# A change to a kernel

A Trainium2 kernel in raw Bass for eight cores. Each change is traced through the code before it is run; then its result is given, and at the end why.

## The inputs

From the reference program:

~~~python
kernel_name = 'mk_sandwich_d1_jaxref_2048_9138f5'
~~~

The reference program's inputs, by name, type and shape, before any split over the cores:

~~~text
L0_attn_hidden_states: float32 [4, 2048, 2048]
L0_attn_wq_a: float32 [2048, 64]
L0_attn_q_a_norm_w: float32 [64]
L0_attn_wq_b: float32 [64, 2048]
L0_attn_wkv_a: float32 [2048, 128]
L0_attn_kv_a_norm_w: float32 [64]
L0_attn_wkv_b: float32 [64, 2048]
L0_attn_wo: float32 [1024, 2048]
L0_ffn_W: float32 [2048, 2048]
L0_ffn_b: float32 [2048]
L0_ffn_lora_A: float32 [8, 16, 2048]
L0_ffn_lora_B: float32 [8, 2048, 16]
L0_ffn_gate_w: float32 [8, 2048]
L0_ffn_gate_b: float32 [8]
~~~

## The kernel

This version passes the check below. Parts that the changes do not touch are left out, as marked.

~~~python
import contextlib
import math
import numpy as np
import concourse.bass as bass
import concourse.mybir as mybir
from concourse.bass_utils import run_bass_kernel_spmd
F32 = mybir.dt.float32
BF16 = mybir.dt.bfloat16
AF = mybir.ActivationFunctionType
ALU = mybir.AluOpType
AX = mybir.AxisListType
D = 2048
SEQ = 2048
NB = 4
NH = 16
RT_F = 16
RT_O = 8
NQ = 1024
NU = 2 * NH * RT_F
W = 3
NG = -(-NU // W)
NE = 6
LAG = 2
NS = 2
NOB = 4
NX = 5
SCALE = 128.0 ** -0.5
EPS_LN = 1e-5
EPS_RMS = 1e-6
GR = 4
NXT = 6
NST = 4
NLN = 4
NPE = 8
X_USES = []
for _rt in range(RT_F):
    if _rt >= 2 * GR and _rt % GR == 0:
        X_USES += [("V", GR * (_rt // GR - 2) + i, half) for i in (2, 3) for half in (0, 1)]
    if _rt >= GR and _rt % GR == 1:
        X_USES.append(("R", _rt // GR - 1))
    if _rt >= GR and _rt % GR == 3:
        X_USES += [("V", GR * (_rt // GR - 1) + i, half) for i in (0, 1) for half in (0, 1)]
X_USES += [("V", RT_F - GR - 2 + i, half) for i in (0, 1) for half in (0, 1)]
X_USES.append(("R", RT_F // GR - 1))
N_XA = len(X_USES)
X_USES += [("V", RT_F - GR + i, half) for i in range(GR) for half in (0, 1)]
X_AT = {use: k for k, use in enumerate(X_USES)}
def _yarn_cos_sin(seq_len=SEQ, dim=64):
    ROPE_BASE, FACTOR = 10000.0, 40.0
    BETA_FAST, BETA_SLOW = 32.0, 1.0
    ORIG_MAX, MSCALE = 4096, 0.707
    def mscale(scale, m=1.0):
        if scale <= 1:
            return 1.0
        return 0.1 * m * math.log(scale) + 1.0
# ... lines 56 to 58 left out
    def corr_dim(num_rot):
        return dim * math.log(ORIG_MAX / (num_rot * 2 * math.pi)) / (2 * math.log(ROPE_BASE))
# ... lines 61 to 75 left out
_PERM = np.arange(64).reshape(32, 2).T.reshape(64).copy()
_PERM_ROT = _PERM[(np.arange(64) + 32) % 64].copy()
class Ev:
    def __init__(self, st, nc, name):
        self.sem = st.enter_context(nc.semaphore(name))
        self.n = 0
    def after(self, inst):
        inst.then_inc(self.sem, 1)
        self.n += 1
        return self.n
class Stretch:
    def __init__(self, nc, at, end):
        self.nc, self.at, self.end = nc, at, end
    def take(self, name, shape, dt=BF16):
        size = int(np.prod(shape[1:])) * (4 if dt == F32 else 2)
        t = self.nc.alloc_sbuf_tensor_at(name, shape, dt, offset=self.at)
        self.at += -(-size // 32) * 32
        assert self.at <= self.end, (name, self.at, self.end)
        return t
SB_LO, SB_HI = 16512, 229344
def build_full():
    nc = bass.Bass("TRN2", target_bir_lowering=False)
    def din(name, shape):
        return nc.dram_tensor(name, shape, F32, kind="ExternalInput").ap()
# ... lines 100 to 104 left out
    wqnt_d = din("wqnt", [64, NH * 64])
    wknt_d = din("wknt", [64, NH * 64])
# ... lines 107 to 116 left out
    out_d = nc.dram_tensor("out", [NQ, D], F32, kind="ExternalOutput").ap()
    with contextlib.ExitStack() as ST:
        E = ST.enter_context
        def sem(name):
            return E(nc.semaphore(name))
# ... lines 122 to 126 left out
        qnw_b = always.take("qnw_b", [64, 1], F32)
# ... lines 128 to 134 left out
        rqT = qmem.take("rqT", [128, NQ])
        wqbaug_b = qmem.take("wqbaug_b", [128, NH * 192 + 64])
# ... lines 137 to 141 left out
        QX = [amem.take(f"QX{i}", [128, 512]) for i in range(3)]
# ... lines 143 to 159 left out
        wqnt_b = one.take("wqnt_b", [64, NH * 64])
        wknt_b = one.take("wknt_b", [64, NH * 64])
# ... lines 162 to 164 left out
        rstd = [one.take(f"rstd{i}", [128, 1], F32) for i in range(NST)]
        nbias = [one.take(f"nbias{i}", [128, 1], F32) for i in range(NST)]
        xtmp = [one.take(f"xtmp{i}", [128, D], F32) for i in range(NXT)]
        lnb = [one.take(f"lnb{i}", [128, D]) for i in range(NLN)]
        slab = [one.take(f"slab{i}", [128, RT_F * 512]) for i in range(2)]
# ... lines 170 to 199 left out
        psP = [PS1.enter_context(nc.psum_tensor(f"psP{i}", [128, 1024], F32)) for i in range(2)]
        psA = PS1.enter_context(nc.psum_tensor("psA", [128, 512], F32))
        psB = PS1.enter_context(nc.psum_tensor("psB", [128, 512], F32))
        psX = [PS1.enter_context(nc.psum_tensor(f"psX{i}", [128, 512], F32)) for i in range(2)]
        PS1.close()
        PS2 = contextlib.ExitStack()
        psS = [PS2.enter_context(nc.psum_tensor(f"psS{i}", [128, W * 512], F32)) for i in range(NS)]
        psO = [PS2.enter_context(nc.psum_tensor(f"psO{i}", [128, 512], F32)) for i in range(2)]
        PS2.close()
        psW = E(nc.psum_tensor("psW", [128, 2048], F32))
        psF = E(nc.psum_tensor("psF", [128, 2048], F32))
        d_small, d_rope, d_wq = sem("d_small"), sem("d_rope"), sem("d_wq")
        d_wqk, d_wkvbv, d_ident = sem("d_wqk"), sem("d_wkvbv"), sem("d_ident")
# ... lines 213 to 218 left out
        d_last = sem("d_last")
        d_ob = [sem(f"d_ob{i}") for i in range(NOB)]
        p_eps, p_V1, p_blk = sem("p_eps"), sem("p_V1"), sem("p_blk")
        v_wq, v_stat, x_ln = sem("v_wq"), sem("v_stat"), sem("x_ln")
        a_lnrs, a_rstd, a_sq, a_lns, a_rs = sem("a_lnrs"), sem("a_rstd"), sem("a_sq"), sem("a_lns"), sem("a_rs")
        d_T = [sem(f"d_T{i}") for i in range(NLN)]
        t_T, a_slab = sem("t_T"), sem("a_slab")
        v_nb = sem("v_nb")
        t_PA, t_PB, t_X, x_X = sem("t_PA"), sem("t_PB"), sem("t_X"), sem("x_X")
        v_kp, v_ct, v_VL = sem("v_kp"), sem("v_ct"), sem("v_VL")
        p_row = sem("p_row")
        t_wqk, v_wqk, p_one = sem("t_wqk"), sem("v_wqk"), sem("p_one")
        t_S, t_O, t_Qa, t_Qb = sem("t_S"), sem("t_O"), sem("t_Qa"), sem("t_Qb")
        a_exp = sem("a_exp")
        v_qa, v_qx, v_ob = sem("v_qa"), sem("v_qx"), sem("v_ob")
# ... lines 234 to 238 left out
        t_F, v_mvf, a_rf, v_nbo, v_y, a_out = sem("t_F"), sem("v_mvf"), sem("a_rf"), sem("v_nbo"), sem("v_y"), sem("a_out")
        vs = Ev(ST, nc, "v_self")
        as_ = Ev(ST, nc, "a_self")
        blk = E(nc.Block())
        @blk.sync
        def _sync(sp):
            def load(rt):
                sp.dma_start(out=xtmp[rt % NXT][:, :],
                             in_=x_full[rt * 128:(rt + 1) * 128, :]).then_inc(d_x[rt % NXT], 16)
            for rt in range(NXT):
                load(rt)
            for dst, src in ((qnw_b, qnw_d), (kvnw_b, kvnw_d), (gateb_b, gateb_d)):
                sp.dma_start(out=dst[:, :], in_=src[:, :]).then_inc(d_small, 16)
            for rt in range(RT_F):
                sp.wait_ge(x_ln, rt + 1)
                if rt + NXT < RT_F:
                    load(rt + NXT)
                if rt >= NPE:
                    if rt >= 2 * GR:
                        sp.wait_ge(t_PB, rt // GR - 1)
                    sp.dma_start_transpose(
                        out=slab[rt // GR % 2][:, :].rearrange("p (t r) -> p t r", r=512)[
                            :, :, rt % GR * 128:(rt % GR + 1) * 128],
                        in_=lnb[rt % NLN][:, :]).then_inc(d_T[rt % NLN], 16)
            for pi in range(NH):
                c, p = divmod(pi, NH // 2)
                sp.wait_ge(v_ob, 2 * pi + 2)
                sp.dma_start_transpose(
                    out=woL[p][:, c * 512:(c + 1) * 512].rearrange("p (t r) -> p t r", r=128),
                    in_=Ob[pi % NOB][:, :]).then_inc(d_ob[pi % NOB], 16)
                if pi == NH - 2:
                    sp.wait_ge(v_qx, 2 * NH)
                    for q in range(2):
                        sp.dma_start(out=xr[q][:, :],
                                     in_=x_full[q * 128:(q + 1) * 128, :]).then_inc(d_xr[q], 16)
            sp.wait_ge(t_S, NG)
            sp.wait_ge(t_O, 2 * NH)
            for q in range(2, NX):
                sp.dma_start(out=xr[q][:, :],
                             in_=x_full[q * 128:(q + 1) * 128, :]).then_inc(d_xr[q], 16)
            def flip2(q):
                sp.wait_ge(v_ln2, q + 1)
                if q >= 2:
                    sp.wait_ge(t_F, 4 * (q - 1))
                sp.dma_start_transpose(out=lnT2[q % 2][:, :].rearrange("p (t r) -> p t r", r=128),
                                       in_=ln2b[q % 2][:, :]).then_inc(d_T2[q % 2], 16)
            flip2(0)
            flip2(1)
            for q in range(RT_O - 1):
                sp.wait_ge(a_out, q + 1)
                sp.dma_start(out=out_d[q * 128:(q + 1) * 128, :],
                             in_=xr[q % NX][:, :]).then_inc(d_out[q % NX], 16)
                if q + NX < RT_O:
                    sp.wait_ge(d_out[q % NX], 16 * (q // NX + 1))
                    sp.dma_start(out=xr[q % NX][:, :],
                                 in_=x_full[(q + NX) * 128:(q + NX + 1) * 128, :]).then_inc(d_xr[q % NX], 16)
                if q + 2 < RT_O:
                    flip2(q + 2)
            for c in range(4):
                sp.wait_ge(a_out, RT_O + c)
                sp.dma_start(out=out_d[(RT_O - 1) * 128:RT_O * 128, c * 512:(c + 1) * 512],
                             in_=xr[(RT_O - 1) % NX][:, c * 512:(c + 1) * 512]).then_inc(d_last, 16)
            for i in range(NX):
                sp.wait_ge(d_out[i], 16 * len(range(i, RT_O - 1, NX)))
            sp.wait_ge(d_last, 64)
        @blk.gpsimd
        def _pool(pl):
# ... lines 306 to 313 left out
            pl.wait_ge(p_blk, 3)
            pl.memset(rqT[64:128, :], 0.0).then_inc(p_one, 1)
            pl.wait_ge(p_one, 1)
            pl.memset(wqbaug_b[64:128, :], 0.0).then_inc(p_one, 1)
            pl.wait_ge(p_one, 2)
            pl.memset(wqbaug_b[0:64, NH * 192:], 0.0).then_inc(p_one, 1)
            pl.wait_ge(p_one, 3)
            pl.wait_ge(v_stat, 1)
            pl.dma_start(out=wqkva_b[:, :], in_=wqkva_d[:, :]).then_inc(d_wqkva, 16)
            pl.wait_ge(v_stat, 3)
            pl.dma_start(out=cosk_b[:, :], in_=cosk_d[:, :]).then_inc(d_rope, 16)
            pl.dma_start(out=sink_b[:, :], in_=sink_d[:, :]).then_inc(d_rope, 16)
            pl.dma_start(out=wkvbv_b[:, :], in_=wkvbv_d[:, :]).then_inc(d_wkvbv, 16)
            pl.wait_ge(v_stat, 5)
            pl.dma_start(out=wqbaug_b[0:64, 0:NH * 192], in_=wqbaug_d[:, :]).then_inc(d_wq, 16)
            pl.dma_start(out=wqnt_b[:, :], in_=wqnt_d[:, :]).then_inc(d_wqk, 16)
            pl.dma_start(out=wknt_b[:, :], in_=wknt_d[:, :]).then_inc(d_wqk, 16)
            for rt in range(RT_F):
                pl.memset(Vsb[rt][:, :].rearrange("p (h c) -> p h c", c=65)[:, :, 64:65],
                          1.0).then_inc(p_V1, 1)
# ... lines 334 to 336 left out
            pl.dma_start(out=brow_b[0:1, :], in_=brow_d[:, :]).then_inc(d_rows, 16)
            pl.wait_ge(t_PB, RT_F // GR)
            pl.dma_start(out=wo_b[:, :].rearrange("p (t c) -> p t c", c=D),
                         in_=wo_d.rearrange("(t p) c -> p t c", p=128)).then_inc(d_wo, 16)
# ... lines 341 to 345 left out
        @blk.tensor
        def _tensor(te):
            def transposes(rt):
                te.wait_ge(x_ln, rt + 1)
                for half in range(2):
                    if rt >= 1:
                        te.wait_ge(a_slab, 2 * rt - 1 + half)
                    for t in range(8):
                        tt = half * 8 + t
                        mm = te.matmul(psP[half][:, t * 128:(t + 1) * 128],
                                       lnb[rt % NLN][:, tt * 128:(tt + 1) * 128], ident_b[:, :],
                                       start=True, stop=True)
                    mm.then_inc(t_T, 1)
            def project_a(g):
                if g == 0:
                    te.wait_ge(d_wqkva, 16)
                for rt in range(GR * g, GR * (g + 1)):
                    if rt >= NPE:
                        te.wait_ge(d_T[rt % NLN], 16 * ((rt - NPE) // NLN + 1))
                if GR * g < NPE:
                    te.wait_ge(a_slab, 2 * min(GR * (g + 1), NPE))
                if g >= 1:
                    te.wait_ge(a_sq, g)
                    te.wait_ge(v_ct, g)
                for t in range(RT_F):
                    mm = te.matmul(psA[:, :], wqkva_b[:, t * 256:t * 256 + 128],
                                   slab[g % 2][:, t * 512:(t + 1) * 512], start=(t == 0),
                                   stop=(t == RT_F - 1), skip_group_check=True)
                mm.then_inc(t_PA, 1)
            def project_b(g):
                for t in range(RT_F):
                    mm = te.matmul(psB[:, :], wqkva_b[:, t * 256 + 128:(t + 1) * 256],
                                   slab[g % 2][:, t * 512:(t + 1) * 512], start=(t == 0),
                                   stop=(t == RT_F - 1), skip_group_check=True)
                mm.then_inc(t_PB, 1)
            def wait_x(k):
                if 2 <= k < N_XA + 2:
                    te.wait_ge(x_X, k - 1)
                elif k >= N_XA + 2:
                    te.wait_ge(v_VL, k - 1 - N_XA)
            def squares(g):
                k = X_AT["R", g]
                if g == 0:
                    te.wait_ge(p_blk, 3)
                te.wait_ge(a_sq, g + 1)
                wait_x(k)
                te.matmul(psX[k % 2][:, :], blk_f[:, :], sq[:, :], start=True,
                          stop=True).then_inc(t_X, 1)
            def values(rt):
                if rt == 0:
                    te.wait_ge(d_wkvbv, 16)
                te.wait_ge(v_ct, rt // GR + 1)
                for half in range(2):
                    k = X_AT["V", rt, half]
                    wait_x(k)
                    te.matmul(psX[k % 2][:, :], cT[0:64, rt * 128:(rt + 1) * 128],
                              wkvbv_b[:, half * 512:(half + 1) * 512], start=True,
                              stop=True).then_inc(t_X, 1)
            def merge_qk():
                te.wait_ge(d_wqk, 32)
                for h in range(NH):
                    mm = te.matmul(psP[0][0:64, h * 64:(h + 1) * 64], wqnt_b[:, h * 64:(h + 1) * 64],
                                   wknt_b[:, h * 64:(h + 1) * 64], start=True, stop=True)
                mm.then_inc(t_wqk, 1)
            def first_query(h, ps):
                te.matmul(ps[:, 0:512], wqbaug_b[:, h * 192:h * 192 + 128], rqT[:, 0:512],
                          start=True, stop=True).then_inc(t_Qa, 1)
                te.matmul(ps[:, 512:1024], wqbaug_b[:, h * 192 + 128:h * 192 + 256], rqT[:, 0:512],
                          start=True, stop=True).then_inc(t_Qb, 1)
            te.wait_ge(d_ident, 16)
            for rt in range(RT_F):
                g = rt // GR - 1
                if g >= 1 and rt % GR == 0:
                    values(GR * g - 2)
                    values(GR * g - 1)
                if g >= 0 and rt % GR == 0:
                    project_a(g)
                if rt < NPE:
                    transposes(rt)
                if g >= 0 and rt % GR == 0:
                    project_b(g)
                if g >= 0 and rt % GR == 1:
                    squares(g)
                if g >= 0 and rt % GR == 3:
                    values(GR * g)
                    values(GR * g + 1)
                if rt == NPE + 1:
                    te.wait_ge(a_slab, 2 * NPE)
                    merge_qk()
                if rt == NPE + 2:
                    te.wait_ge(v_wq, 1)
                    te.wait_ge(v_wqk, 1)
                    te.wait_ge(p_one, 3)
                    te.wait_ge(v_ct, 1)
                    first_query(0, psP[1])
                    first_query(1, psP[0])
            values(RT_F - GR - 2)
            values(RT_F - GR - 1)
            project_a(RT_F // GR - 1)
            project_b(RT_F // GR - 1)
            def query_a(i):
                c, h = divmod(i, NH)
                mm = te.matmul(psO[(i + 1) % 2][:, :], wqbaug_b[:, h * 192:h * 192 + 128],
                               rqT[:, c * 512:(c + 1) * 512], start=True, stop=True)
                if i >= 3:
                    mm._wait_ge(v_ob, i - 2)
                mm.then_inc(t_Qa, 1)
            def query_b(i):
                c, h = divmod(i, NH)
                te.matmul(psO[(i + 1) % 2][:, :], wqbaug_b[:, h * 192 + 128:h * 192 + 256],
                          rqT[:, c * 512:(c + 1) * 512], start=True,
                          stop=True).then_inc(t_Qb, 1)._wait_ge(v_qa, i + 1)
            def scores(e):
                for j, u in enumerate(range(e * W, min((e + 1) * W, NU))):
                    i, kt = divmod(u, RT_F)
                    if kt == 0:
                        te.wait_ge(v_qx, i + 1)
                    mm = te.matmul(psS[e % NS][:, j * 512:(j + 1) * 512],
                                   cT[:, kt * 128:(kt + 1) * 128], QX[i % 3][:, :],
                                   start=True, stop=True)
                    if j == 0 and e >= NS:
                        mm._wait_ge(a_exp, e - NS + 1)
                mm.then_inc(t_S, 1)
            def attend(e):
                for j, u in enumerate(range(e * W, min((e + 1) * W, NU))):
                    i, kt = divmod(u, RT_F)
                    h = i % NH
                    if kt == 0:
                        if i == 0:
                            te.wait_ge(v_VL, 2 * GR)
                        elif i + 1 < 2 * NH:
                            te.wait_ge(v_qx, i + 2)
                        else:
                            te.wait_ge(v_ob, i - 1)
# ... lines 480 to 484 left out
                    if kt == RT_F - 1:
                        mm.then_inc(t_O, 1)
                    if kt == 4 and i + 2 < 2 * NH:
                        query_a(i + 2)
# ... lines 489 to 510 left out
            def project_part(q, ps, c, pairs):
                for p in pairs:
                    mm = te.matmul(ps[:, c * 512:(c + 1) * 512], woL[p][:, q * 128:(q + 1) * 128],
                                   wo_b[:, p * D + c * 512:p * D + (c + 1) * 512],
                                   start=(p == 0), stop=(p == 7), skip_group_check=True)
                return mm
            def project_out(q, ps):
                for c in range(4):
                    project_part(q, ps, c, range(8)).then_inc(t_W, 1)
            def gate(q):
                te.wait_ge(d_T2[q % 2], 16 * (q // 2 + 1))
                te.wait_ge(v_x1, q + 1)
                for t in range(RT_F):
                    mm = te.matmul(psW[:, 0:136], lnT2[q % 2][:, t * 128:(t + 1) * 128],
                                   agw_b[:, t * 136:(t + 1) * 136], start=(t == 0),
                                   stop=(t == RT_F - 1), skip_group_check=True)
                mm.then_inc(t_A, 1)
            def feed(q, c):
                for t in range(RT_F):
                    if q == 0 and c == 0:
                        te.wait_ge(d_wt[t], 16)
                    te.matmul(psF[:, c * 512:(c + 1) * 512], lnT2[q % 2][:, t * 128:(t + 1) * 128],
                              Wt_sb[t][:, c * 512:(c + 1) * 512], start=(t == 0), stop=False,
                              skip_group_check=True)
            def flip_xa(q):
                te.wait_ge(v_xaw, q + 1)
                te.matmul(psF[:, 1536:1664], xaw[q % 2][:, :], ident_b[:, :], start=True,
                          stop=True).then_inc(t_XT, 1)
            def feed_end(q, c):
                te.matmul(psF[:, c * 512:(c + 1) * 512], xaT[q % 2][:, :],
                          bcat_b[:, c * 512:(c + 1) * 512], start=False, stop=False,
                          skip_group_check=True)
                te.matmul(psF[:, c * 512:(c + 1) * 512], ones_b[:, :],
                          brow_b[:, c * 512:(c + 1) * 512], start=False, stop=True,
                          skip_group_check=True).then_inc(t_F, 1)
            te.wait_ge(d_wo, 16)
            for i in range(NOB):
# ... lines 548 to 578 left out
        def _scalar(ac):
            def inv_std(rt):
                i2 = rt % NST
                ac.wait_ge(v_stat, rt + 1)
                if rt >= NST:
                    ac.wait_ge(x_ln, rt - NST + 1)
                ac.activation(rstd[i2][:, :], mv[i2][:, 1:2], AF.Ln,
                              bias=eps_b[:, 0:1]).then_inc(a_lnrs, 1)
                ac.wait_ge(a_lnrs, rt + 1)
                ac.activation(rstd[i2][:, :], rstd[i2][:, :], AF.Exp,
                              scale=-0.5).then_inc(a_rstd, 1)
            def slab_out(rt):
                for half in range(2):
                    ac.wait_ge(t_T, 2 * rt + half + 1)
                    if rt >= 2 * GR and half == 0:
                        ac.wait_ge(t_PB, rt // GR - 1)
                    ac.activation(
                        slab[rt // GR % 2][:, :].rearrange("p (t r) -> p t r", r=512)[
                            :, half * 8:(half + 1) * 8, rt % GR * 128:(rt % GR + 1) * 128],
                        psP[half][:, :].rearrange("p (t r) -> p t r", r=128),
                        AF.Identity).then_inc(a_slab, 1)
            def norm(rt):
                i2 = rt % NST
                ac.wait_ge(v_nb, rt - NPE + 1)
                if rt - NLN >= NPE:
                    ac.wait_ge(d_T[rt % NLN], 16 * ((rt - NPE) // NLN))
                else:
                    ac.wait_ge(t_T, 2 * (rt - NLN + 1))
                ac.activation(lnb[rt % NLN][:, :], xtmp[rt % NXT][:, :], AF.Identity,
                              bias=nbias[i2][:, 0:1], scale=rstd[i2][:, 0:1]).then_inc(x_ln, 1)
            def square(g):
                own = g < RT_O // GR
                ac.wait_ge(t_PA, g + 1)
                if g >= 1:
                    ac.wait_ge(t_X, X_AT["R", g - 1] + 1)
                mm = ac.activation(sq[0:64, :], psA[0:64, :], AF.Square)
                if own:
                    ac.wait_ge(t_PB, g + 1)
                    mm = ac.activation(sq[64:128, :], psB[0:64, :], AF.Square)
                mm.then_inc(a_sq, 1)
            def inv_rms(g):
                k = X_AT["R", g]
                n = 128 if g < RT_O // GR else 64
                ac.wait_ge(t_X, k + 1)
                if g >= 1:
                    ac.wait_ge(v_ct, g)
                ac.activation(rs[0:n, :], psX[k % 2][0:n, :], AF.Ln, scale=1.0 / 64.0,
                              bias=eps_r[0:n, 0:1]).then_inc(x_X, 1)
                ac.wait_ge(x_X, k + 1)
                ac.activation(rs[0:n, :], rs[0:n, :], AF.Exp, scale=-0.5).then_inc(a_rs, 1)
            def values_out(rt):
                for half in range(2):
                    k = X_AT["V", rt, half]
                    ac.wait_ge(t_X, k + 1)
                    ac.activation(
                        Vsb[rt][:, half * 520:(half + 1) * 520].rearrange("p (h c) -> p h c", c=65)[:, :, 0:64],
                        psX[k % 2][:, :].rearrange("p (h c) -> p h c", c=64),
                        AF.Identity).then_inc(x_X, 1)
            ac.wait_ge(p_eps, 2)
            inv_std(0)
            inv_std(1)
            for rt in range(RT_F):
                g = rt // GR - 1
                if rt + 2 < RT_F:
                    inv_std(rt + 2)
                if g >= 1 and rt % GR == 0:
                    values_out(GR * g - 2)
                    values_out(GR * g - 1)
                if rt < NPE:
                    slab_out(rt)
                else:
                    norm(rt)
                if g >= 0 and rt % GR == 0:
                    square(g)
                if g >= 0 and rt % GR == 1:
                    inv_rms(g)
                if g >= 0 and rt % GR == 3:
                    values_out(GR * g)
                    values_out(GR * g + 1)
            values_out(RT_F - GR - 2)
            values_out(RT_F - GR - 1)
            square(RT_F // GR - 1)
            def exponential(e):
                n = min(W, NU - e * W) * 512
                ac.activation(eS[e % NE][:, 0:n], psS[e % NS][:, 0:n], AF.Exp,
                              scale=SCALE).then_inc(a_exp, 1)._wait_ge(t_S, e + 1)
            exponential(0)
            inv_rms(RT_F // GR - 1)
            for e in range(1, NG):
                exponential(e)
            def rsd(dst, mvt):
                n = as_.after(ac.activation(dst[:, :], mvt[:, 1:2], AF.Ln, bias=eps_b[:, 0:1]))
                ac.wait_ge(as_.sem, n)
                return ac.activation(dst[:, :], dst[:, :], AF.Exp, scale=-0.5)
            def rs_wo(q):
                ac.wait_ge(v_mvb, q + 1)
                rsd(rstdb[q % 2], mvb[q % 2]).then_inc(a_rb, 1)
            def rs_ln2(q):
                ac.wait_ge(v_mvc, q + 1)
                rsd(rstdc[q % 2], mvc[q % 2]).then_inc(a_rc, 1)
            def rs_ff(q):
                ac.wait_ge(v_mvf, q + 1)
                rsd(rstdf[q % 2], mvf[q % 2]).then_inc(a_rf, 1)
            def gate_out(q):
                ac.wait_ge(t_A, q + 1)
                if q >= 2:
                    ac.wait_ge(v_xaw, q - 1)
                ac.activation(a_sb[q % 2][:, :], psW[:, 0:136], AF.Identity).then_inc(a_A, 1)
            def gate_exp(q):
                ac.wait_ge(v_e2, q + 1)
                ac.activation(e2s[:, :], e2s[:, :], AF.Exp).then_inc(a_e2, 1)
            def xa_out(q):
                ac.wait_ge(t_XT, q + 1)
                if q >= 2:
                    ac.wait_ge(t_F, 4 * (q - 1))
                ac.activation(xaT[q % 2][:, :], psF[:, 1536:1664], AF.Identity).then_inc(a_xaT, 1)
            def shift_out(q):
                ac.wait_ge(v_nbo, q + 1)
                for c in range(4 if q == RT_O - 1 else 1):
                    cols = slice(c * 512, (c + 1) * 512) if q == RT_O - 1 else slice(0, D)
                    ac.wait_ge(v_y, q + 1 + c)
                    ac.activation(xr[q % NX][:, cols], xr[q % NX][:, cols], AF.Identity,
                                  bias=nbo[q % 2][:, 0:1]).then_inc(a_out, 1)
            rs_wo(0)
            rs_ln2(0)
# ... lines 704 to 722 left out
        def _vector(ve):
            def ln_stats(rt):
                i2 = rt % NST
                ve.wait_ge(d_x[rt % NXT], 16 * (rt // NXT + 1))
                for i in range(4):
                    n = vs.after(ve.bn_stats(st6[i2][:, i * 6:(i + 1) * 6],
                                             xtmp[rt % NXT][:, i * 512:(i + 1) * 512]))
                ve.wait_ge(vs.sem, n)
                if rt >= NST:
                    ve.wait_ge(a_lnrs, rt - NST + 1)
                    ve.wait_ge(x_ln, rt - NST + 1)
                ve.bn_aggr(mv[i2][:, :], st6[i2][:, :]).then_inc(v_stat, 1)
            def norm(rt):
                i2 = rt % NST
                ve.wait_ge(a_rstd, rt + 1)
                if rt - NLN >= NPE:
                    ve.wait_ge(d_T[rt % NLN], 16 * ((rt - NPE) // NLN))
                elif rt >= NLN:
                    ve.wait_ge(t_T, 2 * (rt - NLN + 1))
                ve.tensor_scalar(lnb[rt % NLN][:, :], xtmp[rt % NXT][:, :], mv[i2][:, 0:1],
                                 rstd[i2][:, 0:1], ALU.subtract, op1=ALU.mult).then_inc(x_ln, 1)
            def norm_bias(rt):
                i2 = rt % NST
                ve.wait_ge(a_rstd, rt + 1)
                if rt >= NST:
                    ve.wait_ge(x_ln, rt - NST + 1)
                ve.scalar_tensor_tensor(nbias[i2][:, :], mv[i2][:, 0:1], -1.0, rstd[i2][:, :],
                                        ALU.mult, ALU.mult).then_inc(v_nb, 1)
            def rope_keys(g):
                cols = slice(g * 512, (g + 1) * 512)
                if g == 0:
                    ve.wait_ge(d_rope, 32)
                ve.wait_ge(t_PB, g + 1)
                if g >= 1:
                    ve.wait_ge(v_kp, g)
                if g >= 2:
                    ve.wait_ge(v_qx, g - 1)
                ve.tensor_tensor(u_s[:, :], psA[64:128, :], cosk_b[:, cols], ALU.mult)
                n = vs.after(ve.tensor_tensor(t_s[:, :], psB[64:128, :], sink_b[:, cols], ALU.mult))
                ve.wait_ge(vs.sem, n)
                ve.tensor_tensor(cT[64:128, cols], u_s[:, :], t_s[:, :], ALU.add).then_inc(v_kp, 1)
            def latents(g):
                cols = slice(g * 512, (g + 1) * 512)
                if g == 0:
                    ve.wait_ge(d_small, 48)
                ve.wait_ge(a_rs, g + 1)
                if g < RT_O // GR:
                    ve.tensor_tensor(rqT[0:64, cols], psB[0:64, :], rs[64:128, :], ALU.mult)
                ve.scalar_tensor_tensor(cT[0:64, cols], psA[0:64, :], kvnw_b[:, 0:1], rs[0:64, :],
                                        ALU.mult, ALU.mult).then_inc(v_ct, 1)
            wq3 = wqbaug_b[0:64, 0:NH * 192].rearrange("p (h c) -> p h c", c=192)
            def query(i, ps_a, ps_b):
                c = i // NH
                cols = slice(c * 512, (c + 1) * 512)
                ve.wait_ge(t_Qa, i + 1)
                if i >= 3:
                    ve.wait_ge(t_S, ((i - 2) * RT_F - 1) // W + 1)
                if i >= 1:
                    ve.wait_ge(v_qx, i)
                ve.tensor_copy(QX[i % 3][0:64, :], ps_a[0:64, :])
                ve.tensor_tensor(u_s[:, :], ps_a[64:128, :], cosk_b[:, cols],
                                 ALU.mult).then_inc(v_qa, 1)
                ve.wait_ge(t_Qb, i + 1)
                n = vs.after(ve.tensor_tensor(t_s[:, :], ps_b[0:64, :], sink_b[:, cols], ALU.mult))
                ve.wait_ge(vs.sem, n)
                ve.tensor_tensor(QX[i % 3][64:128, :], u_s[:, :], t_s[:, :],
                                 ALU.add).then_inc(v_qx, 1)
            ln_stats(0)
            ln_stats(1)
            for rt in range(RT_F):
                g = rt // GR - 1
                if rt + 2 < RT_F:
                    ln_stats(rt + 2)
                if rt < NPE:
                    norm(rt)
                else:
                    norm_bias(rt)
                if g >= 0 and rt % GR == 1:
                    rope_keys(g)
                if g >= 0 and rt % GR == 2:
                    latents(g)
                if rt == NPE - 1:
                    ve.wait_ge(d_wq, 16)
                    ve.wait_ge(d_small, 48)
                    ve.tensor_scalar(wq3[:, :, 64:192], wq3[:, :, 64:192], qnw_b[:, 0:1], None,
                                     ALU.mult).then_inc(v_wq, 1)
                if rt == NPE + 1:
                    ve.wait_ge(t_wqk, 1)
                    ve.wait_ge(v_wq, 1)
                    ve.tensor_scalar(wq3[:, :, 0:64], psP[0][0:64, :].rearrange("p (h c) -> p h c", c=64),
                                     qnw_b[:, 0:1], None, ALU.mult).then_inc(v_wqk, 1)
                if rt == NPE + 3:
                    ve.wait_ge(v_kp, 2)
                    query(0, psP[1][:, 0:512], psP[1][:, 512:1024])
                if rt == NPE + 6:
                    ve.wait_ge(v_kp, 3)
                    query(1, psP[0][:, 0:512], psP[0][:, 512:1024])
            def heads_out(i):
                pi, ph = divmod(i, 2)
                ps3 = psO[i % 2][:, 0:260].rearrange("p (t k) -> p t k", k=65)
                ve.wait_ge(t_O, i + 1)
                n = vs.after(ve.reciprocal(rec[ph][:, :].rearrange("p (t k) -> p t k", k=1),
                                           ps3[:, :, 64:65]))
                if ph == 0 and pi >= NOB:
                    ve.wait_ge(d_ob[pi % NOB], 16 * (pi // NOB))
                ve.wait_ge(vs.sem, n)
                ve.tensor_tensor(
                    Ob[pi % NOB][:, :].rearrange("p (t k) -> p t k", k=128)[:, :, ph * 64:(ph + 1) * 64],
                    ps3[:, :, 0:64], bass.AP(rec[ph], 0, [[4, 128], [1, 4], [0, 64]]),
                    ALU.mult).then_inc(v_ob, 1)
            rope_keys(RT_F // GR - 1)
            latents(RT_F // GR - 1)
            ve.wait_ge(p_V1, RT_F)
            for rt in range(RT_F - GR, RT_F):
                for half in range(2):
                    k = X_AT["V", rt, half]
                    ve.wait_ge(t_X, k + 1)
                    ve.tensor_copy(
                        Vsb[rt][:, half * 520:(half + 1) * 520].rearrange("p (h c) -> p h c", c=65)[:, :, 0:64],
                        psX[k % 2][:, :].rearrange("p (h c) -> p h c", c=64)).then_inc(v_VL, 1)
            ve.wait_ge(v_kp, RT_F // GR)
            for i in range(2 * NH):
                if i >= 1:
# ... lines 846 to 848 left out
            heads_out(2 * NH - 1)
            def wo_stats(q, ps, c):
                ve.wait_ge(t_W, 4 * q + c + 1)
                return vs.after(ve.bn_stats(st6b[q % 2][:, c * 6:(c + 1) * 6],
                                            ps[:, c * 512:(c + 1) * 512]))
            def wo_mean(q, n):
                ve.wait_ge(vs.sem, n)
                ve.bn_aggr(mvb[q % 2][:, :], st6b[q % 2][:, :]).then_inc(v_mvb, 1)
            def wo_add(q, ps):
                xq = xr[q % NX]
                ve.wait_ge(a_rb, q + 1)
                ve.wait_ge(d_xr[q % NX], 16 * (q // NX + 1))
                ve.scalar_tensor_tensor(xq[:, :], ps[:, :], rstdb[q % 2][:, 0:1], xq[:, :],
                                        ALU.mult, ALU.add).then_inc(v_x1, 1)
                ve.wait_ge(v_x1, q + 1)
                for c in range(4):
# ... lines 865 to 870 left out
            def ln2(q):
                ve.wait_ge(a_rc, q + 1)
                if q >= 2:
                    ve.wait_ge(d_T2[q % 2], 16 * (q // 2))
                ve.tensor_scalar(ln2b[q % 2][:, :], xr[q % NX][:, :], mvc[q % 2][:, 0:1],
                                 rstdc[q % 2][:, 0:1], ALU.subtract, op1=ALU.mult).then_inc(v_ln2, 1)
            def gate_a(q):
                ve.wait_ge(a_A, q + 1)
                n = vs.after(ve.tensor_tensor(lg[:, :], a_sb[q % 2][:, 128:136], gateb_b[:, :],
                                              ALU.add))
                ve.wait_ge(vs.sem, n)
                n = vs.after(ve.max(m8[:, :], lg[:, :]))
                ve.wait_ge(vs.sem, n)
                ve.tensor_tensor(e2s[:, :], m8[:, 1:2], m8[:, 0:1], ALU.subtract).then_inc(v_e2, 1)
# ... lines 885 to 906 left out
            def ff_stats(q, c):
                ve.wait_ge(t_F, 4 * q + c + 1)
                return vs.after(ve.bn_stats(st6f[q % 2][:, c * 6:(c + 1) * 6],
                                            psF[:, c * 512:(c + 1) * 512]))
            def ff_mean(q, n):
                ve.wait_ge(vs.sem, n)
                ve.bn_aggr(mvf[q % 2][:, :], st6f[q % 2][:, :]).then_inc(v_mvf, 1)
# ... lines 914 to 958 left out
def make_in_maps(ins):
# ... lines 960 to 967 left out
    W = np.asarray(ins["L0_ffn_W"], dtype=np.float32)
# ... lines 969 to 1004 left out
        b, half = c // 2, c % 2
# ... lines 1006 to 1012 left out
def kernel(**ins):
    in_maps = make_in_maps(ins)
    nc = build_full()
    res = run_bass_kernel_spmd(nc, in_maps, core_ids=list(range(8)))
    out = np.empty((NB, SEQ, D), np.float32)
    for c in range(8):
        b, half = c // 2, c % 2
        out[b, half * NQ:(half + 1) * NQ, :] = np.asarray(res.results[c]["out"])
    return out
~~~

## The check

Each version is built for the chip and then run in the instruction-level simulator with its race detector on. The run must end, and the outputs must be finite and agree with the reference within bounds. A version can fail by a data race, a semaphore race, a deadlock, NaN or inf, wrong values, a read of memory that it has not written, or a refusal by the build. The simulator fills memory that was never written with NaN and refuses most reads of bytes that still belong to an earlier tile. The race detector takes semaphore waits and drains, with what follows from them, as order. Queue order serves between TensorE's matmuls and transposes, except in the row-tile case below; on another engine it does not order a compute instruction's write after an earlier compute instruction's read, whatever the distance. It also counts as data races, when nothing orders them, two engines on one PSUM bank and 32-partition quadrant, reads included; two matmuls from different row tiles of one tiling mode into one bank and quadrant; and two Pool instructions in which different Q7 cores both read or both write the same 16 partitions, the cores being counted from each operand's start partition. A wait on an engine's compute instruction covers its earlier compute instructions. Most reads of SBUF or PSUM bytes last written under another tensor's name are refused, padding included.

## Change 1, to the kernel above

~~~diff
--- before.py
+++ after.py
@@ -31,16 +31,16 @@
 NXT = 6
 NST = 4
 NLN = 4
-NPE = 8
+ACT_NORM = (6, 10, 14)
 X_USES = []
 for _rt in range(RT_F):
-    if _rt >= 2 * GR and _rt % GR == 0:
-        X_USES += [("V", GR * (_rt // GR - 2) + i, half) for i in (2, 3) for half in (0, 1)]
     if _rt >= GR and _rt % GR == 1:
         X_USES.append(("R", _rt // GR - 1))
-    if _rt >= GR and _rt % GR == 3:
-        X_USES += [("V", GR * (_rt // GR - 1) + i, half) for i in (0, 1) for half in (0, 1)]
-X_USES += [("V", RT_F - GR - 2 + i, half) for i in (0, 1) for half in (0, 1)]
+    if _rt == GR + 3:
+        X_USES += [("M", 0), ("M", 1)]
+    if _rt >= 2 * GR:
+        X_USES += [("V", _rt - 2 * GR, half) for half in (0, 1)]
+X_USES += [("V", RT_F - 2 * GR + i, half) for i in range(GR) for half in (0, 1)]
 X_USES.append(("R", RT_F // GR - 1))
 N_XA = len(X_USES)
 X_USES += [("V", RT_F - GR + i, half) for i in range(GR) for half in (0, 1)]
@@ -221,13 +221,12 @@
         p_eps, p_V1, p_blk = sem("p_eps"), sem("p_V1"), sem("p_blk")
         v_wq, v_stat, x_ln = sem("v_wq"), sem("v_stat"), sem("x_ln")
         a_lnrs, a_rstd, a_sq, a_lns, a_rs = sem("a_lnrs"), sem("a_rstd"), sem("a_sq"), sem("a_lns"), sem("a_rs")
-        d_T = [sem(f"d_T{i}") for i in range(NLN)]
         t_T, a_slab = sem("t_T"), sem("a_slab")
         v_nb = sem("v_nb")
         t_PA, t_PB, t_X, x_X = sem("t_PA"), sem("t_PB"), sem("t_X"), sem("x_X")
         v_kp, v_ct, v_VL = sem("v_kp"), sem("v_ct"), sem("v_VL")
         p_row = sem("p_row")
-        t_wqk, v_wqk, p_one = sem("t_wqk"), sem("v_wqk"), sem("p_one")
+        p_one = sem("p_one")
         t_S, t_O, t_Qa, t_Qb = sem("t_S"), sem("t_O"), sem("t_Qa"), sem("t_Qb")
         a_exp = sem("a_exp")
         v_qa, v_qx, v_ob = sem("v_qa"), sem("v_qx"), sem("v_ob")
@@ -239,6 +238,7 @@
         t_F, v_mvf, a_rf, v_nbo, v_y, a_out = sem("t_F"), sem("v_mvf"), sem("a_rf"), sem("v_nbo"), sem("v_y"), sem("a_out")
         vs = Ev(ST, nc, "v_self")
         as_ = Ev(ST, nc, "a_self")
+        wq3 = wqbaug_b[0:64, 0:NH * 192].rearrange("p (h c) -> p h c", c=192)
         blk = E(nc.Block())
         @blk.sync
         def _sync(sp):
@@ -253,13 +253,6 @@
                 sp.wait_ge(x_ln, rt + 1)
                 if rt + NXT < RT_F:
                     load(rt + NXT)
-                if rt >= NPE:
-                    if rt >= 2 * GR:
-                        sp.wait_ge(t_PB, rt // GR - 1)
-                    sp.dma_start_transpose(
-                        out=slab[rt // GR % 2][:, :].rearrange("p (t r) -> p t r", r=512)[
-                            :, :, rt % GR * 128:(rt % GR + 1) * 128],
-                        in_=lnb[rt % NLN][:, :]).then_inc(d_T[rt % NLN], 16)
             for pi in range(NH):
                 c, p = divmod(pi, NH // 2)
                 sp.wait_ge(v_ob, 2 * pi + 2)
@@ -318,16 +311,16 @@
             pl.wait_ge(p_one, 2)
             pl.memset(wqbaug_b[0:64, NH * 192:], 0.0).then_inc(p_one, 1)
             pl.wait_ge(p_one, 3)
-            pl.wait_ge(v_stat, 1)
+            pl.wait_ge(v_stat, 2)
             pl.dma_start(out=wqkva_b[:, :], in_=wqkva_d[:, :]).then_inc(d_wqkva, 16)
-            pl.wait_ge(v_stat, 3)
+            pl.wait_ge(v_stat, 4)
+            pl.dma_start(out=wqnt_b[:, :], in_=wqnt_d[:, :]).then_inc(d_wqk, 16)
+            pl.dma_start(out=wknt_b[:, :], in_=wknt_d[:, :]).then_inc(d_wqk, 16)
             pl.dma_start(out=cosk_b[:, :], in_=cosk_d[:, :]).then_inc(d_rope, 16)
             pl.dma_start(out=sink_b[:, :], in_=sink_d[:, :]).then_inc(d_rope, 16)
             pl.dma_start(out=wkvbv_b[:, :], in_=wkvbv_d[:, :]).then_inc(d_wkvbv, 16)
-            pl.wait_ge(v_stat, 5)
+            pl.wait_ge(v_stat, 6)
             pl.dma_start(out=wqbaug_b[0:64, 0:NH * 192], in_=wqbaug_d[:, :]).then_inc(d_wq, 16)
-            pl.dma_start(out=wqnt_b[:, :], in_=wqnt_d[:, :]).then_inc(d_wqk, 16)
-            pl.dma_start(out=wknt_b[:, :], in_=wknt_d[:, :]).then_inc(d_wqk, 16)
             for rt in range(RT_F):
                 pl.memset(Vsb[rt][:, :].rearrange("p (h c) -> p h c", c=65)[:, :, 64:65],
                           1.0).then_inc(p_V1, 1)
@@ -359,11 +352,7 @@
             def project_a(g):
                 if g == 0:
                     te.wait_ge(d_wqkva, 16)
-                for rt in range(GR * g, GR * (g + 1)):
-                    if rt >= NPE:
-                        te.wait_ge(d_T[rt % NLN], 16 * ((rt - NPE) // NLN + 1))
-                if GR * g < NPE:
-                    te.wait_ge(a_slab, 2 * min(GR * (g + 1), NPE))
+                te.wait_ge(a_slab, 2 * GR * (g + 1))
                 if g >= 1:
                     te.wait_ge(a_sq, g)
                     te.wait_ge(v_ct, g)
@@ -401,48 +390,48 @@
                     te.matmul(psX[k % 2][:, :], cT[0:64, rt * 128:(rt + 1) * 128],
                               wkvbv_b[:, half * 512:(half + 1) * 512], start=True,
                               stop=True).then_inc(t_X, 1)
-            def merge_qk():
-                te.wait_ge(d_wqk, 32)
-                for h in range(NH):
-                    mm = te.matmul(psP[0][0:64, h * 64:(h + 1) * 64], wqnt_b[:, h * 64:(h + 1) * 64],
-                                   wknt_b[:, h * 64:(h + 1) * 64], start=True, stop=True)
-                mm.then_inc(t_wqk, 1)
-            def first_query(h, ps):
-                te.matmul(ps[:, 0:512], wqbaug_b[:, h * 192:h * 192 + 128], rqT[:, 0:512],
+            def merge_qk(half):
+                k = X_AT["M", half]
+                if half == 0:
+                    te.wait_ge(d_wqk, 32)
+                wait_x(k)
+                for h in range(8 * half, 8 * (half + 1)):
+                    mm = te.matmul(psX[k % 2][0:64, h % 8 * 64:(h % 8 + 1) * 64],
+                                   wqnt_b[:, h * 64:(h + 1) * 64], wknt_b[:, h * 64:(h + 1) * 64],
+                                   start=True, stop=True)
+                mm.then_inc(t_X, 1)
+            def first_query(h):
+                te.matmul(psP[h][:, 0:512], wqbaug_b[:, h * 192:h * 192 + 128], rqT[:, 0:512],
                           start=True, stop=True).then_inc(t_Qa, 1)
-                te.matmul(ps[:, 512:1024], wqbaug_b[:, h * 192 + 128:h * 192 + 256], rqT[:, 0:512],
+                te.matmul(psP[h][:, 512:1024], wqbaug_b[:, h * 192 + 128:h * 192 + 256], rqT[:, 0:512],
                           start=True, stop=True).then_inc(t_Qb, 1)
             te.wait_ge(d_ident, 16)
             for rt in range(RT_F):
                 g = rt // GR - 1
-                if g >= 1 and rt % GR == 0:
-                    values(GR * g - 2)
-                    values(GR * g - 1)
                 if g >= 0 and rt % GR == 0:
                     project_a(g)
-                if rt < NPE:
-                    transposes(rt)
+                transposes(rt)
                 if g >= 0 and rt % GR == 0:
                     project_b(g)
                 if g >= 0 and rt % GR == 1:
                     squares(g)
-                if g >= 0 and rt % GR == 3:
-                    values(GR * g)
-                    values(GR * g + 1)
-                if rt == NPE + 1:
-                    te.wait_ge(a_slab, 2 * NPE)
-                    merge_qk()
-                if rt == NPE + 2:
-                    te.wait_ge(v_wq, 1)
-                    te.wait_ge(v_wqk, 1)
-                    te.wait_ge(p_one, 3)
-                    te.wait_ge(v_ct, 1)
-                    first_query(0, psP[1])
-                    first_query(1, psP[0])
-            values(RT_F - GR - 2)
-            values(RT_F - GR - 1)
+                if rt == GR + 3:
+                    merge_qk(0)
+                    merge_qk(1)
+                if rt >= 2 * GR:
+                    values(rt - 2 * GR)
+            values(RT_F - 2 * GR)
+            values(RT_F - 2 * GR + 1)
+            te.wait_ge(a_slab, 2 * RT_F)
+            te.wait_ge(x_X, X_AT["M", 1] + 1)
+            te.wait_ge(v_wq, 1)
+            te.wait_ge(p_one, 3)
+            first_query(0)
+            first_query(1)
             project_a(RT_F // GR - 1)
+            values(RT_F - 2 * GR + 2)
             project_b(RT_F // GR - 1)
+            values(RT_F - 2 * GR + 3)
             def query_a(i):
                 c, h = divmod(i, NH)
                 mm = te.matmul(psO[(i + 1) % 2][:, :], wqbaug_b[:, h * 192:h * 192 + 128],
@@ -599,11 +588,8 @@
                         AF.Identity).then_inc(a_slab, 1)
             def norm(rt):
                 i2 = rt % NST
-                ac.wait_ge(v_nb, rt - NPE + 1)
-                if rt - NLN >= NPE:
-                    ac.wait_ge(d_T[rt % NLN], 16 * ((rt - NPE) // NLN))
-                else:
-                    ac.wait_ge(t_T, 2 * (rt - NLN + 1))
+                ac.wait_ge(v_nb, ACT_NORM.index(rt) + 1)
+                ac.wait_ge(t_T, 2 * (rt - NLN + 1))
                 ac.activation(lnb[rt % NLN][:, :], xtmp[rt % NXT][:, :], AF.Identity,
                               bias=nbias[i2][:, 0:1], scale=rstd[i2][:, 0:1]).then_inc(x_ln, 1)
             def square(g):
@@ -634,6 +620,14 @@
                         Vsb[rt][:, half * 520:(half + 1) * 520].rearrange("p (h c) -> p h c", c=65)[:, :, 0:64],
                         psX[k % 2][:, :].rearrange("p (h c) -> p h c", c=64),
                         AF.Identity).then_inc(x_X, 1)
+            def merge_out(half):
+                k = X_AT["M", half]
+                if half == 0:
+                    ac.wait_ge(v_wq, 1)
+                ac.wait_ge(t_X, k + 1)
+                ac.activation(wq3[:, half * 8:(half + 1) * 8, 0:64],
+                              psX[k % 2][0:64, :].rearrange("p (h c) -> p h c", c=64),
+                              AF.Identity, scale=qnw_b[:, 0:1]).then_inc(x_X, 1)
             ac.wait_ge(p_eps, 2)
             inv_std(0)
             inv_std(1)
@@ -641,22 +635,20 @@
                 g = rt // GR - 1
                 if rt + 2 < RT_F:
                     inv_std(rt + 2)
-                if g >= 1 and rt % GR == 0:
-                    values_out(GR * g - 2)
-                    values_out(GR * g - 1)
-                if rt < NPE:
-                    slab_out(rt)
-                else:
+                if rt in ACT_NORM:
                     norm(rt)
+                slab_out(rt)
                 if g >= 0 and rt % GR == 0:
                     square(g)
                 if g >= 0 and rt % GR == 1:
                     inv_rms(g)
-                if g >= 0 and rt % GR == 3:
-                    values_out(GR * g)
-                    values_out(GR * g + 1)
-            values_out(RT_F - GR - 2)
-            values_out(RT_F - GR - 1)
+                if rt == GR + 3:
+                    merge_out(0)
+                    merge_out(1)
+                if rt >= 2 * GR:
+                    values_out(rt - 2 * GR)
+            for rt in range(RT_F - 2 * GR, RT_F - GR):
+                values_out(rt)
             square(RT_F // GR - 1)
             def exponential(e):
                 n = min(W, NU - e * W) * 512
@@ -735,9 +727,7 @@
             def norm(rt):
                 i2 = rt % NST
                 ve.wait_ge(a_rstd, rt + 1)
-                if rt - NLN >= NPE:
-                    ve.wait_ge(d_T[rt % NLN], 16 * ((rt - NPE) // NLN))
-                elif rt >= NLN:
+                if rt >= NLN:
                     ve.wait_ge(t_T, 2 * (rt - NLN + 1))
                 ve.tensor_scalar(lnb[rt % NLN][:, :], xtmp[rt % NXT][:, :], mv[i2][:, 0:1],
                                  rstd[i2][:, 0:1], ALU.subtract, op1=ALU.mult).then_inc(x_ln, 1)
@@ -755,8 +745,6 @@
                 ve.wait_ge(t_PB, g + 1)
                 if g >= 1:
                     ve.wait_ge(v_kp, g)
-                if g >= 2:
-                    ve.wait_ge(v_qx, g - 1)
                 ve.tensor_tensor(u_s[:, :], psA[64:128, :], cosk_b[:, cols], ALU.mult)
                 n = vs.after(ve.tensor_tensor(t_s[:, :], psB[64:128, :], sink_b[:, cols], ALU.mult))
                 ve.wait_ge(vs.sem, n)
@@ -770,7 +758,6 @@
                     ve.tensor_tensor(rqT[0:64, cols], psB[0:64, :], rs[64:128, :], ALU.mult)
                 ve.scalar_tensor_tensor(cT[0:64, cols], psA[0:64, :], kvnw_b[:, 0:1], rs[0:64, :],
                                         ALU.mult, ALU.mult).then_inc(v_ct, 1)
-            wq3 = wqbaug_b[0:64, 0:NH * 192].rearrange("p (h c) -> p h c", c=192)
             def query(i, ps_a, ps_b):
                 c = i // NH
                 cols = slice(c * 512, (c + 1) * 512)
@@ -793,30 +780,19 @@
                 g = rt // GR - 1
                 if rt + 2 < RT_F:
                     ln_stats(rt + 2)
-                if rt < NPE:
+                if rt in ACT_NORM:
+                    norm_bias(rt)
+                else:
                     norm(rt)
-                else:
-                    norm_bias(rt)
-                if g >= 0 and rt % GR == 1:
+                if g >= 0 and rt % GR == 2:
                     rope_keys(g)
-                if g >= 0 and rt % GR == 2:
+                if g >= 0 and rt % GR == 3:
                     latents(g)
-                if rt == NPE - 1:
+                if rt == GR + 2:
                     ve.wait_ge(d_wq, 16)
                     ve.wait_ge(d_small, 48)
                     ve.tensor_scalar(wq3[:, :, 64:192], wq3[:, :, 64:192], qnw_b[:, 0:1], None,
                                      ALU.mult).then_inc(v_wq, 1)
-                if rt == NPE + 1:
-                    ve.wait_ge(t_wqk, 1)
-                    ve.wait_ge(v_wq, 1)
-                    ve.tensor_scalar(wq3[:, :, 0:64], psP[0][0:64, :].rearrange("p (h c) -> p h c", c=64),
-                                     qnw_b[:, 0:1], None, ALU.mult).then_inc(v_wqk, 1)
-                if rt == NPE + 3:
-                    ve.wait_ge(v_kp, 2)
-                    query(0, psP[1][:, 0:512], psP[1][:, 512:1024])
-                if rt == NPE + 6:
-                    ve.wait_ge(v_kp, 3)
-                    query(1, psP[0][:, 0:512], psP[0][:, 512:1024])
             def heads_out(i):
                 pi, ph = divmod(i, 2)
                 ps3 = psO[i % 2][:, 0:260].rearrange("p (t k) -> p t k", k=65)
@@ -830,6 +806,10 @@
                     Ob[pi % NOB][:, :].rearrange("p (t k) -> p t k", k=128)[:, :, ph * 64:(ph + 1) * 64],
                     ps3[:, :, 0:64], bass.AP(rec[ph], 0, [[4, 128], [1, 4], [0, 64]]),
                     ALU.mult).then_inc(v_ob, 1)
+            ve.wait_ge(v_kp, RT_F // GR - 1)
+            for i in range(2):
+                query(i, psP[i][:, 0:512], psP[i][:, 512:1024])
+            ve.wait_ge(v_qx, 2)
             rope_keys(RT_F // GR - 1)
             latents(RT_F // GR - 1)
             ve.wait_ge(p_V1, RT_F)
~~~

### Trace

1. The diff, hunk by hunk.
 - `NPE` becomes `ACT_NORM = (6, 10, 14)`; `X_USES` is rebuilt with `("M", 0/1)` and one `V` row per trip from rt 8.
 - `d_T`, `t_wqk` and `v_wqk` go; `wq3` moves outward.
 - sync: the transposing DMA into `slab` goes.
 - Pool: `v_stat` thresholds 2, 4, 6; the `wqnt/wknt` loads move earlier.
 - PE: `project_a` waits on `a_slab`; `merge_qk` writes `psX`; `first_query` runs after the loop; all 16 tiles use PE `transposes`.
 - ACT: `norm` for three tiles, `slab_out` for all, new `merge_out` writing `wqbaug_b`.
 - DVE: `norm` waits on `t_T`, the `v_qx` wait leaves `rope_keys`, rope/latents move one trip later, queries 0 and 1 run after the loop.

2. `X_USES` order. rt=5: R0 (k=0). rt=7: M0, M1 (1, 2). rt=8: V0 (3, 4). rt=9: R1 (5), V1 (6, 7). rt=10: V2 (8, 9). rt=11: V3 (10, 11). rt=12: V4 (12, 13). rt=13: R2 (14), V5 (15, 16). rt=14: V6 (17, 18). rt=15: V7 (19, 20). Then V8..V11 (21..28), R3 (29), so `N_XA`=30, and V12..V15 (30..37). PE issues squares before values at 9 and 13, M at 7, values(8), values(9), values(10), values(11): the same order. The code between and after `project_b` that issues R3 and V12..15 is partly left out and unchanged. ACT consumes in the same order: `inv_rms` before `values_out`, `merge_out` at 7, then V8..V11, `square(3)`, `inv_rms(3)`. x_X reaches k+1 after use k.

3. Is `x_ln` ambiguous with two engines incrementing it? DVE does tiles 0-5, ACT 6, DVE 7-9, and so on. For DVE `norm(7)`: `ve.wait_ge(t_T, 2 * (rt - NLN + 1))` gives t_T 8, tile 3 only. DVE has `norm_bias(6)` before it, and ACT's `norm(6)` may not be done when `norm(7)` increments. Then x_ln=7 could come from tile 7, not tile 6. DVE runs `ln_stats(8)` at trip 6 and `ln_stats(9)` at trip 7. At DVE trip 6 `ln_stats(8)` precedes `norm_bias(6)`; at trip 7, `ln_stats(9)` precedes `norm(7)`. `ln_stats(9)` waits `ve.wait_ge(x_ln, rt - NST + 1)` = 6: only tiles 0-5. It also waits d_x[3] ≥ 32 for tile 9, whose load is issued after x_ln≥4. Neither implies tile 6.

4. Other DVE waits at trips 6 and 7. Trip 6 after `norm_bias(6)`: `rope_keys(0)` waits `t_PB` 1; `latents` is at rt%4==3, after `norm(7)`. The `GR + 2` block at rt=6 waits d_wq. `norm(7)` first waits `a_rstd` ≥ 8. a_rstd 8 comes from ACT `inv_std(7)`, issued at ACT trip rt=5. ACT `norm(6)` is at trip 6, after `inv_std(8)`. So a_rstd 8 does not cover `norm(6)`.

5. Could another route order them? `rope_keys(0)` needs `project_b(0)`, issued by PE at rt=4 after `transposes(4)`, requiring x_ln≥5. Nothing there involves tile 6. Therefore `norm(7)` on DVE and `norm(6)` on ACT have no order: ACT's `norm(6)` waits v_nb 1 and t_T 2*3=6, DVE's waits t_T 8.

6. Does the old code have the same property? In the old version DVE did rt<8 and ACT rt≥8. ACT `norm(8)` waited v_nb 1, from `norm_bias(8)`, which follows DVE `norm(7)` on the same queue, so all increments had an order. The new code returns from ACT to DVE at 6→7, 10→11, 14→15, and this return is the new thing.

7. Consequence for waits: `transposes(6)` does `te.wait_ge(x_ln, 7)`. With tiles 0-5 done, the seventh increment can be from `norm(6)` or `norm(7)`. If `norm(7)` is first, PE reads `lnb[2]` before tile 6 is written, stale tile 2. Sync `load(12)` at rt=6 also waits x_ln 7 and overwrites `xtmp[0]`, which `norm(6)` reads. DVE `ln_stats(10)` waits x_ln 7 too, before overwriting `mv[2]`.

8. Could the actual timing hide it? A race detector judges order, not arrival. x_ln incremented by two engines without order, with a wait at 7 that either can meet: this is the description of a semaphore race. It also leaves accesses to `lnb[2]` unordered (ACT write, PE read). The order through the semaphore is the only link from `norm(6)` to `transposes(6)`.

9. Is there any link PE-side: `transposes(6)` waits a_slab 11 and 12 (`2 * rt - 1 + half`), from `slab_out(5)`, on ACT before `norm(6)`. No cover. For the 10→11 case: `norm(11)` waits a_rstd 12, from `inv_std(11)` at ACT trip 9, and t_T 16 (tile 7); `norm(10)` is at ACT trip 10. DVE between runs `rope_keys(1)` at rt=10, waiting `t_PB` 2 from PE rt=8, and `ln_stats(13)` waits x_ln 10 and `a_lnrs` 10. Open again.

10. The remaining places. `merge_out` writes `wqbaug_b` columns 0:64 per head; `ac.wait_ge(v_wq, 1)` covers d_wq and d_small through DVE. Does PE's zero band matter? p_one 3 covers it. Its scale `qnw_b` is a [P,1] operand on 64 partitions, legal. `first_query` waits `x_X` ≥ 3, a_slab 32 for `psP`, v_wq.
 `first_query` reads `rqT[:, 0:512]` written at `latents(0)`; `values(8)` waits v_ct 3 earlier on PE, which covers it.

11. Deadlock check: PE rt=7 `merge_qk` waits x_X 1 for k=2, from `inv_rms(0)` at ACT trip 5, needing t_X 1. DVE `norm(8)` needs t_T 10, from `transposes(4)`. DVE `rope_keys(0)` at trip 6 needs `project_b(0)`, PE rt=4. PE rt=8 `project_a(1)` needs a_sq 1 and v_ct 1 (DVE trip 7, `latents(0)`, a_rs from ACT trip 5), a_slab 16. ACT trip 7 `merge_out` needs v_wq at DVE trip 6. At the tail, DVE queries wait t_Qa, and PE `first_query` waits only earlier events; `project_a(3)` needs v_ct 3 from DVE trip 15. No cycle.

12. PSUM: psX bank for M writes quadrants 0-1; reuse waits x_X. `slab_out` for rt≥8 waits t_PB before overwriting `slab`. The u_s reuse after queries is fenced by `ve.wait_ge(v_qx, 2)`. These close.

13. Weighing. The unordered pair of increments on `x_ln` from ACT `norm(6)` and DVE `norm(7)` exists on every schedule; a wait for 7 can be met by either. The same gap leaves the `lnb[2]` write and read unordered, so a data race could be named instead, but the threshold shared by two increments is the root. The forecast is a failure as a semaphore race, with a data race second.

Verdict before the run: it fails with a semaphore race (chance of passing: 10 in 100).

### Result

The version failed with a semaphore race.

~~~text
SemaphoreRace: SP (I-221) waits for semaphore $153 x_ln >= 7, which can be met by Activation (I-4772) (incremented it to 7) and also by DVE (I-5410) (incremented it to 8): on hardware the wait may pass after either.
~~~

## Trying a fix

Step 3 found this fault: `x_ln` reaches 7 through Activation I-4772, `norm(6)`, or DVE I-5410, `norm(7)`, and SP I-221 cannot tell which. DVE must wait for the ACT tile before its next increment, likewise at tiles 11 and 15.

~~~diff
--- before.py
+++ after.py
@@ -730,4 +730,6 @@
                 if rt >= NLN:
                     ve.wait_ge(t_T, 2 * (rt - NLN + 1))
+                if rt - 1 in ACT_NORM:
+                    ve.wait_ge(x_ln, rt)
                 ve.tensor_scalar(lnb[rt % NLN][:, :], xtmp[rt % NXT][:, :], mv[i2][:, 0:1],
                                  rstd[i2][:, 0:1], ALU.subtract, op1=ALU.mult).then_inc(x_ln, 1)
~~~

Waits for 7, 11 and 15 put DVE after ACT; `v_nb` already puts ACT after the preceding DVE tile, so all sixteen increments form one chain. No cycle shows: `norm_bias(6)` precedes the new wait, and ACT `norm(6)` needs only `t_T` 6 and trips already fed. The remaining risk is a fault that the first stop hid, chiefly the moved queries on `psP` against the left-out start of the score stage. Chance of passing: 77 in 100.

The patched version passed the check.

The run confirms that the chain holds in the simulator; the patched version was not run on a chip. The patch cures the fault: `x_ln` can reach 7 through `norm(6)` alone. It gives up the overlap of `norm(7)`, `norm(11)` and `norm(15)` with the ACT tile before each. Tiles 11 and 15 rest on the same code, but no run tested them alone. No second fault showed, so the risk named for `psP` did not appear.

## Why change 1 failed

The message names the fault: the wait of SP for 7 can be met by `norm(6)` or by `norm(7)`. It is a race because `norm(7)` is ordered neither after `norm(6)`, whose increment the wait counts, nor after the wait itself. Before the change the single handover, DVE to ACT at rt=8, was ordered by `ac.wait_ge(v_nb, rt - NPE + 1)`, since `norm_bias(8)` follows DVE `norm(7)`, and the work never went back to DVE.

A chip can be harmed (not run): were `norm(7)` first, `load(12)` could overwrite `xtmp[0]` while `norm(6)` reads it, and `transposes(6)` could read tile 2 in `lnb[2]`. The Trainium skill's architecture page calls engines independent and unsynchronised access to the same memory a real hazard.

The trace in hindsight. The forecast of the failure was right. Steps 3 to 5 decided it and hold, and step 7 named the sync wait at rt=6. The trace's second candidate, the unordered write and read of `lnb[2]`, rests on the same missing order: in the patched version the wait of `transposes(6)` for 7 covers `norm(6)`. The result settles the choice between a semaphore and a data race. The 10 to 11 and 14 to 15 handovers are not shown by the message and were not run separately. The pass of the patched version supports steps 10 to 12 in the simulator only. Step 2 set aside partly left-out lines for the R3 and V12 to V15 issue.

To carry over. When a change makes two engines take turns incrementing one counting semaphore, check every handover, in both directions. For each `wait_ge` on the semaphore, where every increment is 1 as on `x_ln` here, an increment that the wait does not count must be ordered after the increments that it counts, or after the wait itself; either is enough. Order in one direction, as `v_nb` gave here, does not order the return.
